# A change to a kernel

A Trainium2 kernel in Tile for eight cores. Each change is traced through the code before it is run; then its result is given, and at the end why.

## The inputs

From the reference program:

~~~python
kernel_name = 'mk_adaln_ffn_d1_seqx_r4_4d2ea3'
~~~

The reference program's inputs, by name, type and shape, before any split over the cores:

~~~text
x: bfloat16 [8, 256, 512]
cond_2048: bfloat16 [8, 512]
L0_cond_W_emb: bfloat16 [512, 1024]
L0_cond_b_emb: bfloat16 [1024]
L0_cond_g_norm: bfloat16 [512]
L0_cond_W_qkv: bfloat16 [512, 1536]
L0_cond_g_q: bfloat16 [32]
L0_cond_g_k: bfloat16 [32]
L0_cond_W_out: bfloat16 [512, 512]
L0_ffn_w1: bfloat16 [1408, 512]
L0_ffn_w2: bfloat16 [512, 1408]
L0_ffn_w3: bfloat16 [1408, 512]
~~~

## The kernel

This version passes the check below. Parts that the changes do not touch are left out, as marked.

~~~python
from contextlib import ExitStack
from concourse import mybir
from concourse.kernels.custom_comms.operand import get_peer_info
from concourse.libnrt import ArmIdentity
BF16 = mybir.dt.bfloat16
F16 = mybir.dt.float16
F32 = mybir.dt.float32
I32 = mybir.dt.int32
ALU = mybir.AluOpType
ACT = mybir.ActivationFunctionType
AX = mybir.AxisListType
ENG = mybir.EngineType
CORES = ("core_a", "core_b", "hbm")
GROUPS = [list(range(8))]
MAGIC = 1536.0
NW = 1408 * 512
SAFE_LOGIT = 70.0
CHUNKS = [(0, 0, 8, 44, 0), (1, 0, 8, 44, 352), (2, 0, 5, 88, 704), (2, 5, 3, 88, 1144)]
PIECES = [(0, slice(0, 256)), (0, slice(256, 512)), (1, slice(0, 256)), (1, slice(256, 512))]
def input_shard_spec():
    return {
        "x": (CORES, None, None),
        "cond_2048": (CORES, None),
        "L0_ffn_w1": (CORES, None),
        "L0_ffn_w2": (CORES, None),
        "L0_ffn_w3": (CORES, None),
    }
def kernel(tc, ins, outs):
# ... lines 29 to 35 left out
    with ExitStack() as stack, tc.sbuf_pool(name="c", bufs=1) as cp, \
# ... lines 37 to 41 left out
        cvec = cp.tile([4, 128], BF16, name="cvec")
        nc.scalar.dma_start(out=cvec[:], in_=cond_d[0].rearrange("(a b) -> a b", b=128))
        x_sb = cp.tile([128, 2, 512], BF16, name="x_sb")
        nc.sync.dma_start(out=x_sb[:], in_=x_d[0].rearrange("(t p) d -> p t d", p=128))
        gvec = cp.tile([12, 128], BF16, name="gvec")
        nc.scalar.dma_start(out=gvec[0:4, :], in_=gn_d[:].rearrange("(a b) -> a b", b=128))
        nc.scalar.dma_start(out=gvec[4:12, :], in_=bemb_d[:].rearrange("(a b) -> a b", b=128))
        wemb = cp.tile([128, 4, 1024], BF16, name="wemb")
# ... lines 50 to 52 left out
        wqkv = cp.tile([128, 4, 1536], BF16, name="wqkv")
        wq_r = wqkv_d[:, :].rearrange("(b p) c -> p b c", p=128)
        def load_qk(h):
            for c in range(2):
                cs = slice(c * 512 + h * 256, c * 512 + h * 256 + 256)
                nc.sync.dma_start(out=wqkv[:, :, cs], in_=wq_r[:, :, cs])
        w13s = cp.tile([88, 2, 2, 512], BF16, name="w13s")
        w2s = cp.tile([64, 1408], BF16, name="w2s")
        load_qk(0)
        nc.sync.dma_start(out=w13s[:, 0], in_=w1_d[:, :].rearrange("(i p) d -> p i d", p=88))
        nc.sync.dma_start(out=w13s[:, 1], in_=w3_d[:, :].rearrange("(i p) d -> p i d", p=88))
        load_qk(1)
        nc.sync.dma_start(out=wqkv[:, :, 1024:1536], in_=wq_r[:, :, 1024:1536])
        w2f = cp.tile([128, 704], BF16, name="w2f")
        wout = cp.tile([128, 4, 512], BF16, name="wout")
        def late_loads():
            nc.gpsimd.dma_start(out=w2f[:], in_=w2_d[:, :].flatten().rearrange("(p f) -> p f", p=128))
            nc.gpsimd.dma_start(out=w2s[:], in_=w2_d[:, :])
            nc.gpsimd.dma_start(out=wout[:], in_=wout_d[:, :].rearrange("(b p) c -> p b c", p=128))
        warm = cp.tile([128, 512], BF16, name="warm")
        nc.vector.memset(warm[:], 0.0)
        onesb = cp.tile([128, 128], BF16, name="onesb")
        nc.vector.memset(onesb[:], 1.0)
        ident = cp.tile([128, 128], BF16, name="ident")
        nc.gpsimd.affine_select(out=ident[:], in_=onesb[:], pattern=[[-1, 128]], compare_op=ALU.is_equal,
                                fill=0.0, base=0, channel_multiplier=1)
        qvec = cp.tile([2, 4, 32], BF16, name="qvec")
        nc.gpsimd.dma_start(out=qvec[0:1], in_=gq_d[None, None, :].broadcast_to([1, 4, 32]))
        nc.gpsimd.dma_start(out=qvec[1:2], in_=gk_d[None, None, :].broadcast_to([1, 4, 32]))
        grow = cp.tile([1, 2, 32], BF16, name="grow")
        nc.gpsimd.dma_start(out=grow[:, 0, :], in_=gq_d[None, :])
        nc.gpsimd.dma_start(out=grow[:, 1, :], in_=gk_d[None, :])
        ones = cp.tile([128, 128], F32, name="ones")
        nc.vector.memset(ones[:], 1.0)
        eps6 = cp.tile([128, 1], F32, name="eps6")
        nc.vector.memset(eps6[:], 1e-6)
        magic = cp.tile([128, 1], F32, name="magic")
        nc.vector.memset(magic[:], MAGIC)
        nmagic = cp.tile([128, 1], F32, name="nmagic")
        nc.vector.memset(nmagic[:], -MAGIC)
        ident16 = cp.tile([128, 128], F16, name="ident16")
        nc.gpsimd.tensor_copy(out=ident16[:], in_=ident[:])
        ind = cp.tile([128, 28], BF16, name="ind")
        nc.vector.memset(ind[:], 0.0)
        e4 = cp.tile([128, 4], BF16, name="e4")
        nc.vector.memset(e4[:], 1.0 / 32)
        e5 = cp.tile([128, 4], BF16, name="e5")
        nc.gpsimd.affine_select(out=e5[:], in_=e4[:], pattern=[[-32, 4]], compare_op=ALU.is_ge,
                                fill=0.0, base=0, channel_multiplier=1)
        nc.gpsimd.affine_select(out=ind[:, 12:16], in_=e5[:], pattern=[[32, 4]], compare_op=ALU.is_ge,
                                fill=0.0, base=31, channel_multiplier=-1)
        ones_big = cp.tile([16, 512], F16, name="ones_big")
        nc.vector.memset(ones_big[:], 1.0)
        bc = cp.tile([16, 4, 4, 32], F16, name="bc")
        nc.gpsimd.affine_select(out=bc[:].rearrange("p a b c -> p (a b) c"),
                                in_=ones_big[:].rearrange("p (a c) -> p a c", c=32),
                                pattern=[[-1, 16], [0, 32]],
                                compare_op=ALU.is_equal, fill=0.0, base=0, channel_multiplier=1)
        sums = cp.tile([128, 3], F32, name="sums")
        nc.vector.memset(sums[:], 0.0)
        v_sb = cp.tile([128, 2, 16, 33], BF16, name="v_sb")
        nc.gpsimd.memset(v_sb[:, :, :, 32:33], 1.0)
        nc.scalar.preload_act_table_set("natural_log_exp_and_others")
        def keep_warm(n, pool=None, tag="s"):
            w_ps = (pool or ps).tile([128, 512], F32, name="w_ps", tag=tag)
            for _ in range(n):
                nc.tensor.matmul(w_ps[:], lhsT=warm[:, 0:128], rhs=warm[:], start=True, stop=True)
        keep_warm(8)
        ssq = cp.tile([128, 2], F32, name="ssq")
        xr = cp.tile([128, 2, 512], BF16, name="xr")
        xrs = cp.tile([128, 2], F32, name="xrs")
        xln = cp.tile([128, 2], F32, name="xln")
        junk = wk.tile([128, 2, 512], BF16, name="junk", tag="junk")
        nc.scalar.activation(out=junk[:, 0, :], in_=x_sb[:, 0, :], func=ACT.Square, accum_out=ssq[:, 0:1])
        nc.vector.scalar_tensor_tensor(out=junk[:, 1, :], in0=x_sb[:, 1, :], scalar=1.0, in1=x_sb[:, 1, :],
                                       op0=ALU.mult, op1=ALU.mult, accum_out=ssq[:, 1:2])
        nc.scalar.activation(out=xln[:], in_=ssq[:], func=ACT.Ln, scale=1.0 / 512, bias=eps6[:])
        nc.scalar.activation(out=xrs[:], in_=xln[:], func=ACT.Exp, scale=-0.5)
        c_ps = pt.tile([128, 4], BF16, name="c_ps", tag="t")
        nc.tensor.transpose(c_ps[:], cvec[:], ident[0:4, 0:4])
        keep_warm(1)
        cond_b = cp.tile([128, 4], BF16, name="cond_b")
        nc.vector.tensor_copy(out=cond_b[:], in_=c_ps[:])
        xT_ps = [pt.tile([128, 4, 128], BF16, name="xT_ps", tag="t") for _ in range(2)]
        xT = cp.tile([128, 4, 256], BF16, name="xT")
        xnT = cp.tile([128, 4, 256], BF16, name="xnT")
        ss_ps = [pq.tile([128, 4], F32, name="ss_ps", tag="q") for _ in range(2)]
        def matvec(i):
            for c in range(4):
                for b in range(4):
                    nc.tensor.matmul(ss_ps[i][:, c:c + 1],
                                     lhsT=wemb[:, b, i * 512 + c * 128:i * 512 + (c + 1) * 128],
                                     rhs=cond_b[:, b:b + 1], start=b == 0, stop=b == 3)
        def xflip(t):
            nc.vector.tensor_scalar(out=xr[:, t, :], in0=x_sb[:, t, :], scalar1=xrs[:, t:t + 1], scalar2=None,
                                    op0=ALU.mult)
            for b in range(4):
                nc.tensor.transpose(xT_ps[t][:, b, :], xr[:, t, b * 128:(b + 1) * 128], ident[:])
            if t == 0:
                nc.scalar.copy(out=xT[:, :, 0:128], in_=xT_ps[0][:])
# ... lines 153 to 159 left out
        g_ps = pt.tile([128, 12], BF16, name="g_ps", tag="t")
        nc.tensor.transpose(g_ps[:], gvec[:], ident[0:12, 0:12])
        gb = cp.tile([128, 12], F32, name="gb")
        nc.vector.tensor_copy(out=gb[:], in_=g_ps[:])
        ss = cp.tile([128, 8], F32, name="ss")
        nc.vector.tensor_tensor(out=ss[:, 0:4], in0=ss_ps[0][:], in1=gb[:, 4:8], op=ALU.add)
        nc.vector.tensor_tensor(out=ss[:, 4:8], in0=ss_ps[1][:], in1=gb[:, 8:12], op=ALU.add)
        a_sc = cp.tile([128, 4], F32, name="a_sc")
        nc.vector.scalar_tensor_tensor(out=a_sc[:], in0=ss[:, 0:4], scalar=1.0, in1=gb[:, 0:4],
                                       op0=ALU.add, op1=ALU.mult)
        q_ps = pt.tile([128, 2], BF16, name="q_ps", tag="t")
        nc.tensor.transpose(q_ps[:], qvec[:].rearrange("p a b -> p (a b)"), ident[0:2, 0:2])
        keep_warm(2)
        for b in range(4):
            nc.vector.tensor_scalar(out=xnT[:, b, :], in0=xT[:, b, :], scalar1=a_sc[:, b:b + 1],
                                    scalar2=ss[:, 4 + b:5 + b], op0=ALU.mult, op1=ALU.add)
        gq_b = cp.tile([128, 2], F32, name="gq_b")
        nc.vector.tensor_copy(out=gq_b[:], in_=q_ps[:])
        gqk = cp.tile([128, 1], F32, name="gqk")
        nc.vector.scalar_tensor_tensor(out=gqk[:], in0=gq_b[:, 0:1], scalar=32 ** -0.5, in1=gq_b[:, 1:2],
                                       op0=ALU.mult, op1=ALU.mult)
        gprod = cp.tile([1, 32], F32, name="gprod")
        gmax = cp.tile([1, 1], F32, name="gmax")
        flag = cp.tile([1, 1], I32, name="flag")
        def flag_of():
            nc.vector.tensor_tensor(out=gprod[:], in0=grow[:, 0, :], in1=grow[:, 1, :], op=ALU.mult)
            nc.vector.tensor_reduce(out=gmax[:], in_=gprod[:], axis=AX.X, op=ALU.max, apply_absolute_value=True)
            nc.vector.tensor_scalar(out=flag[:], in0=gmax[:], scalar1=32 ** 0.5, scalar2=SAFE_LOGIT, op0=ALU.mult,
                                    op1=ALU.is_gt)
        def abs_sum(eng, src, col):
            p, n = src.shape
            if eng is nc.scalar:
                junk2 = wk.tile([128, 1024], BF16, name="junk2", tag="junk2")
                nc.scalar.activation(out=junk2[0:p, 0:n], in_=src, func=ACT.Abs, accum_out=sums[0:p, col:col + 1])
            else:
                eng.tensor_reduce(out=sums[0:p, col:col + 1], in_=src, axis=AX.X, op=ALU.add,
                                  apply_absolute_value=True)
        qk_ps, qk_sb, qkn_sb, rms, rstds, pTs, sq_sb, bc_pss = {}, {}, {}, {}, {}, {}, {}, {}
        o_tok = cp.tile([128, 2, 512], BF16, name="o_tok")
        oT = cp.tile([128, 4, 256], BF16, name="oT")
        def proj(g, h):
            if h == 0:
                if g < 2:
                    qk_ps[g] = pq.tile([128, 512], F32, name="qk_ps", tag="q")[:]
                else:
                    qk_ps[g] = pt.tile([128, 512], F32, name="qk_ps2", tag="t")[:]
            for b in range(4):
                nc.tensor.matmul(qk_ps[g][:, h * 256:(h + 1) * 256],
                                 lhsT=wqkv[:, b, h * 512 + g * 128:h * 512 + (g + 1) * 128],
                                 rhs=xnT[:, b, :], start=b == 0, stop=b == 3)
        def evac(g, eng):
            qk_sb[g] = cp.tile([128, 512], BF16, name=f"qk_sb{g}")
            if eng is nc.scalar:
                nc.scalar.copy(out=qk_sb[g][:], in_=qk_ps[g])
            else:
                nc.vector.tensor_copy(out=qk_sb[g][:], in_=qk_ps[g])
        def squares(g):
            sq_sb[g] = wk.tile([128, 512], BF16, name="sq", tag="sq", bufs=4)
            nc.scalar.activation(out=sq_sb[g][:], in_=qk_ps[g], func=ACT.Square)
        def sumsq(g):
            if g == 0:
                rms[0] = ps.tile([128, 2, 512], F32, name="rms_ps", tag="s")[0:16, 0, 0:256]
            elif g == 2:
                rms[1] = pt.tile([16, 256], F32, name="rms_ps2", tag="t")[:]
            for h in range(2):
                o = 12 - 4 * (2 * h + g % 2)
                nc.tensor.matmul(rms[g // 2], lhsT=ind[:, o:o + 16], rhs=sq_sb[g][:, h * 256:(h + 1) * 256],
                                 start=(g % 2 == 0 and h == 0), stop=(g % 2 == 1 and h == 1))
        def rstd_ln(half):
            rstds["ln", half] = wk.tile([16, 256], F32, name="rln", tag="rln")
            nc.scalar.activation(out=rstds["ln", half][:], in_=rms[half], func=ACT.Ln, bias=eps6[0:16, :])
        def rstd_exp(half):
            rstd = cp.tile([16, 256], F16, name=f"rstd{half}")
            nc.scalar.activation(out=rstd[:], in_=rstds["ln", half][:], func=ACT.Exp, scale=-0.5)
            rstds[half] = rstd
        v_pss = {}
        def vproj(t, bs=(0, 1, 2, 3)):
            if bs[0] == 0:
                v_pss[t] = pt.tile([128, 512], F32, name="v_ps2", tag="t")
            for b in bs:
                nc.tensor.matmul(v_pss[t][:], lhsT=xnT[:, b, t * 128:(t + 1) * 128], rhs=wqkv[:, b, 1024:1536],
                                 start=b == 0, stop=b == 3)
        def vevac(t):
            nc.vector.tensor_copy(out=v_sb[:, t, :, 0:32], in_=v_pss[t][:].rearrange("p (h d) -> p h d", d=32))
        def spread(g):
            bc_ps = pq.tile([128, 512], F32, name="bc_ps", tag="q")
            bc_pss[g] = bc_ps
            for h in range(2):
                nc.tensor.matmul(bc_ps[:, h * 256:(h + 1) * 256],
                                 lhsT=bc[:, 2 * h + g % 2].rearrange("p a b -> p (a b)"), rhs=rstds[g // 2][:],
                                 start=True, stop=True)
        def qknorm(g):
            src, scl = qk_sb[g], bc_pss[g]
            qkn = cp.tile([128, 512], BF16, name=f"qkn{g}")
            qkn_sb[g] = qkn
            nc.vector.scalar_tensor_tensor(out=qkn[:, 0:256], in0=src[:, 0:256], scalar=gqk[:, 0:1],
                                           in1=scl[:, 0:256], op0=ALU.mult, op1=ALU.mult)
            nc.vector.tensor_tensor(out=qkn[:, 256:512], in0=src[:, 256:512], in1=scl[:, 256:512], op=ALU.mult)
        s_pss = {}
        def scores(gs, pr, t):
            s_ps = s_pss[gs, pr, t] = ps.tile([128, 2, 2, 2, 128], F32, name="s_ps", tag="s")
            for n, g in enumerate(gs):
                qkn = qkn_sb[g]
                for kt in range(2):
                    for i in range(2):
                        r = 32 * (2 * pr + i)
                        nc.tensor.matmul(s_ps[:, i, n, kt, :],
                                         lhsT=qkn[r:r + 32, 256 + kt * 128:256 + (kt + 1) * 128],
                                         rhs=qkn[r:r + 32, t * 128:(t + 1) * 128], start=True, stop=True)
        def weigh(gs, pr, t):
            k = len(gs)
            pT = wk.tile([128, 2, k, 2, 128], BF16, name=f"pT{k}", tag=f"pT{k}", bufs=8 if k == 1 else 4)
            nc.scalar.activation(out=pT[:].rearrange("p i a k q -> p i (a k q)"),
                                 in_=s_pss[gs, pr, t][:, :, 0:k].rearrange("p i a k q -> p i (a k q)"), func=ACT.Exp)
            for n, g in enumerate(gs):
                pTs["all", g, pr, t] = pT[:, :, n]
                for i in range(2):
                    for kt in range(2):
                        pTs[g, 2 * pr + i, kt, t] = pT[:, i, n, kt, :]
        o_pss, m_pss = {}, {}
        def pv(t, gs, pool, tag):
            if tag == "s":
                both = pool.tile([128, 2, 512], F32, name="o_ps", tag=tag)
                o_ps = both[:, 0, 0:264].rearrange("p (g j d) -> p g j d", g=2, d=33)
                m_pss[1] = both[:, 1, 0:8].rearrange("p (r f) -> p r f", f=1)
            else:
                o_ps = pool.tile([128, len(gs), 4, 33], F32, name="o_ps", tag=tag)[:]
            o_pss[t, gs] = o_ps
            for k, g in enumerate(gs):
                for j in range(4):
                    for kt in range(2):
                        nc.tensor.matmul(o_ps[:, k, j, 0:33], lhsT=pTs[g, j, kt, t], rhs=v_sb[:, kt, 4 * g + j, :],
                                         start=kt == 0, stop=kt == 1)
        rcs = {}
        def invert(t, gs):
            n = len(gs)
            rcs[t, gs] = wk.tile([128, n, 4, 1], F32, name=f"rc{n}", tag=f"rc{n}")
            nc.vector.reciprocal(out=rcs[t, gs][:], in_=o_pss[t, gs][:, :, :, 32:33])
        def normalise(t, gs):
            o_ps, n = o_pss[t, gs], len(gs)
            if (t, gs) not in rcs:
                invert(t, gs)
            rc = rcs[t, gs]
            nc.vector.tensor_tensor(
                out=o_tok[:, t, gs[0] * 128:(gs[-1] + 1) * 128].rearrange("p (j d) -> p j d", d=32),
                in0=o_ps[:, :, :, 0:32].rearrange("p g j d -> p (g j) d"),
                in1=rc[:].rearrange("p g j o -> p (g j) o").broadcast_to([128, 4 * n, 32]), op=ALU.mult)
        def flip(t, gs, eng=None):
            oT_ps = pt.tile([128, len(gs), 128], BF16, name="oT_ps", tag="t")
            for k, g in enumerate(gs):
                nc.tensor.transpose(oT_ps[:, k, :], o_tok[:, t, g * 128:(g + 1) * 128], ident[:])
            dst = oT[:, gs[0]:gs[-1] + 1, t * 128:(t + 1) * 128]
            if eng is nc.scalar:
                nc.scalar.copy(out=dst, in_=oT_ps[:])
            else:
                nc.vector.tensor_copy(out=dst, in_=oT_ps[:])
        def exp_below_max(t, g, pr, s_ps):
            qkn = qkn_sb[g]
            sv = [x.rearrange("p (k q) -> p k q", k=2) for x in s_ps]
            for kt in range(2):
                for i in range(2):
                    r = 32 * (2 * pr + i)
                    nc.tensor.matmul(sv[i][:, kt, :], lhsT=qkn[r:r + 32, 256 + kt * 128:256 + (kt + 1) * 128],
                                     rhs=qkn[r:r + 32, t * 128:(t + 1) * 128], start=True, stop=True)
            mx = wk.tile([128, 2, 128], BF16, name="mx", tag="mx")
            for i in range(2):
                nc.vector.tensor_reduce(out=mx[:, i], in_=sv[i].rearrange("p k q -> p q k"), axis=AX.X, op=ALU.max)
            mxT = wk.tile([128, 8, 32], BF16, name="mxT", tag="mxT")
            nc.vector.transpose(out=mxT[:].rearrange("p a b -> p (a b)"), in_=mx[:].rearrange("p a b -> p (a b)"))
            m4 = wk.tile([128, 8], BF16, name="m4", tag="m4")
            nc.vector.tensor_reduce(out=m4[:], in_=mxT[:], axis=AX.X, op=ALU.max)
            for h in (64, 32):
                up_half = wk.tile([64, 8], BF16, name="up_half", tag="up_half")
                nc.vector.tensor_copy(out=up_half[0:h, :], in_=m4[h:2 * h, :])
                nc.vector.tensor_tensor(out=m4[0:h, :], in0=m4[0:h, :], in1=up_half[0:h, :], op=ALU.max)
            mrep = wk.tile([128, 8, 32], BF16, name="mrep", tag="mrep")
            for b in range(4):
                nc.vector.tensor_copy(out=mrep[32 * b:32 * b + 32], in_=m4[0:32, :, None].broadcast_to([32, 8, 32]))
            mrow = wk.tile([128, 2, 1, 128], BF16, name="mrow", tag="mrow")
            nc.vector.transpose(out=mrow[:].rearrange("p i o q -> p (i o q)"),
                                in_=mrep[:].rearrange("p a b -> p (a b)"))
            low = wk.tile([128, 2, 2, 128], F32, name="low", tag="low")
            for i in range(2):
                nc.vector.tensor_tensor(out=low[:, i], in0=sv[i], in1=mrow[:, i].broadcast_to([128, 2, 128]),
                                        op=ALU.subtract)
            nc.scalar.activation(out=pTs["all", g, pr, t], in_=low[:], func=ACT.Exp)
        def max_fallback(t):
            with tc.If(unsafe > 0, preferred_fallthrough_block=False):
                s_ps = [(pt if t else pq).tile([128, 256], F32, name="sm_ps", tag="t" if t else "q")[:]
                        for _ in range(2)]
                for g in range(4):
                    for pr in range(2):
                        exp_below_max(t, g, pr, s_ps)
        pay13 = [cp.tile([128, 2, 2, 4, 44], BF16, name="pay130"), cp.tile([128, 2, 4, 88], BF16, name="pay131")]
        pay2 = cp.tile([128, 11, 64], BF16, name="pay2")
        wall13 = [cp.tile([128, 8, 2, 4, n], BF16, name=f"wall13{i}") for i, n in enumerate((44, 44, 88))]
        wall2 = cp.tile([128, 8, 11, 64], BF16, name="wall2")
        mean = cp.tile([128, 4], F32, name="mean")
        nmean = cp.tile([128, 4], F32, name="nmean")
        rmean = cp.tile([128, 4], F32, name="rmean")
        every = [cp.tile([128, 8, n], F32, name=f"every{n}") for n in (2, 1)]
        wqs = {}
        def send_sums(i):
            src = sums[:, 0:2] if i == 0 else sums[:, 2:3]
            inc = cc.remote_dma_broadcast_einops(every[i][:], src, remote_sem=cc.sems[4 + i],
                                                 repeat="R p f -> S p R f")
            cc.wait_inc(cc.sems[4 + i], inc, acquire=[every[i][:]])
        def means_sum(i):
            if i == 0:
                m_pss[i] = pt.tile([128, 8, 2], F32, name="m_ps", tag="t")[:]
            nc.tensor.matmul(m_pss[i], lhsT=ones[:], rhs=every[i][:], start=True, stop=True)
        def means(i):
            cs = slice(0, 2) if i == 0 else slice(2, 3)
            if i == 0:
                means_sum(i)
            m_ps = m_pss[i]
            nc.vector.tensor_reduce(out=mean[:, cs], in_=m_ps.rearrange("p r f -> p f r"), axis=AX.X, op=ALU.add)
            nc.vector.tensor_scalar(out=mean[:, cs], in0=mean[:, cs], scalar1=1.0 / NW, scalar2=1e-5, op0=ALU.mult,
                                    op1=ALU.max)
            nc.vector.tensor_scalar(out=nmean[:, cs], in0=mean[:, cs], scalar1=-1.0, scalar2=None, op0=ALU.mult)
            nc.vector.reciprocal(out=rmean[:, cs], in_=mean[:, cs])
        wcls = {}
        def wclip13(i, w):
            if w == 0:
                wcls[i] = wk.tile([88, 2, 512], BF16, name="wcl", tag="wcl")
                wqs[i] = wk.tile([88, 2, 512], F16, name="wq", tag="wq")
            nc.vector.tensor_scalar(out=wcls[i][:, w], in0=w13s[:, w, i], scalar1=mean[0:88, w:w + 1],
                                    scalar2=nmean[0:88, w:w + 1], op0=ALU.min, op1=ALU.max)
        def wround13(i, w, eng):
            eng.tensor_scalar(out=wqs[i][:, w], in0=wcls[i][:, w], scalar1=rmean[0:88, w:w + 1],
                              scalar2=MAGIC, op0=ALU.mult, op1=ALU.add)
        wt_pss = {}
        def wflip13(i):
            wt_ps = wt_pss[i] = pt.tile([128, 2, 4, 88], F16, name="wt_ps", tag="t")
            for w in range(2):
                for b in range(4):
                    nc.tensor.transpose(wt_ps[:, w, b, :], wqs[i][:, w, b * 128:(b + 1) * 128], ident16[0:88, 0:88])
        def wevac13(i, eng):
            wt_ps = wt_pss[i]
            if i == 0:
                dst = pay13[0][:].rearrange("p q w b c -> p q (w b) c")
                src = wt_ps[:].rearrange("p w b (q c) -> p q (w b) c", q=2)
            else:
                dst, src = (z[:].rearrange("p w b c -> p (w b c)") for z in (pay13[1], wt_ps))
            if eng is nc.scalar:
                nc.scalar.activation(out=dst, in_=src, func=ACT.Identity, bias=nmagic[:])
            else:
                nc.vector.tensor_scalar(out=dst, in0=src, scalar1=MAGIC, scalar2=None, op0=ALU.subtract)
        def wquant2():
            wcl2 = cp.tile([64, 1408], BF16, name="wcl2")
            wq2 = cp.tile([64, 2, 8, 88], F16, name="wq2")
            nc.vector.tensor_scalar(out=wcl2[:], in0=w2s[:], scalar1=mean[0:64, 2:3], scalar2=nmean[0:64, 2:3],
                                    op0=ALU.min, op1=ALU.max)
            cl = wcl2[:].rearrange("p (r i c) -> p i r c", i=2, c=88)
            for dst, src in ((wq2[:, 0].rearrange("p r (a c) -> p (r a c)", c=44).rearrange(
                    "p (q r c) -> p q r c", q=2, c=44), cl[:, 0].rearrange("p r (q c) -> p q r c", c=44)),
                    (wq2[:, 1], cl[:, 1])):
                nc.gpsimd.tensor_scalar(out=dst, in0=src, scalar1=rmean[0:64, 2:3], scalar2=MAGIC, op0=ALU.mult,
                                        op1=ALU.add)
            wqs[2] = wq2
        def wflip2():
            wt_ps = pt.tile([128, 11, 64], F16, name="wt2_ps", tag="t")
            src = wqs[2][:].rearrange("p i r c -> p (i r c)")
            for j in range(11):
                nc.tensor.transpose(wt_ps[:, j, :], src[:, j * 128:(j + 1) * 128], ident16[0:64, 0:64])
            nc.scalar.activation(out=pay2[:].rearrange("p j c -> p (j c)"), in_=wt_ps[:].rearrange("p j c -> p (j c)"),
                                 func=ACT.Identity, bias=nmagic[:])
        walls = (*wall13, wall2)
        def send_weight(*ks):
            for k in ks:
                src = (pay13[0][:, 0], pay13[0][:, 1], pay13[1][:], pay2[:])[k]
                dst = walls[k]
                pat = "p r j c -> p r (j c)" if k == 3 else "p r w b c -> p r (w b c)"
                inc = cc.remote_dma_broadcast_einops(dst[:].rearrange(pat), src.rearrange(pat.replace(" r", "")),
                                                     remote_sem=cc.sems[k], repeat="R p f -> S p R f")
                cc.wait_inc(cc.sems[k], inc, acquire=[dst[:]])
        fins = [cp.tile([128, cs.stop - cs.start], BF16, name=f"fin{k}") for k, (_, cs) in enumerate(PIECES)]
        st = [dict(), dict()]
        def outproj(t, i, gs):
            tk = slice(t * 128, (t + 1) * 128)
            if gs[0] == 0:
                if t == 0 and i:
                    y_ps = ps.tile([128, 2, 512], F32, name="y_ps", tag="s")[:, 0, 0:256]
                else:
                    y_ps = pq.tile([128, 256], F32, name="y_ps", tag="q")[:]
                st[t]["y", i] = y_ps
            y_ps = st[t]["y", i]
            for g in gs:
                own = g // 2 == i
                res = y_ps[:, (g % 2) * 128:(g % 2 + 1) * 128]
                if own and g == 3:
                    nc.tensor.matmul(res, lhsT=oT[:, g, tk], rhs=ident[:], start=False, stop=False,
                                     skip_group_check=True)
                nc.tensor.matmul(y_ps, lhsT=oT[:, g, tk], rhs=wout[:, g, i * 256:(i + 1) * 256], start=g == 0,
                                 stop=g == 3)
                if own and g < 3:
                    nc.tensor.matmul(res, lhsT=oT[:, g, tk], rhs=ident[:], start=False, stop=False,
                                     skip_group_check=True)
        def yquant(t):
            y_ps = [st[t]["y", i] for i in range(2)]
            am = wk.tile([128, 2], F32, name="am", tag="am")
            nc.vector.tensor_reduce(out=am[:, 0:1], in_=y_ps[0], axis=AX.X, op=ALU.max, apply_absolute_value=True)
            top = wk.tile([128, 1], F32, name="top", tag="top")
            nc.vector.tensor_scalar(out=top[:], in0=am[:, 0:1], scalar1=1e-5, scalar2=None, op0=ALU.max)
            nc.vector.tensor_reduce(out=am[:, 1:2], in_=y_ps[1], axis=AX.X, op=ALU.max, apply_absolute_value=True)
            dq = wk.tile([128, 1], F32, name="dq", tag="dq")
            nc.vector.tensor_scalar(out=dq[:], in0=am[:, 1:2], scalar1=top[:], scalar2=1.0 / 127, op0=ALU.max,
                                    op1=ALU.mult)
            sc = wk.tile([128, 1], F32, name="sc", tag="sc")
            nc.vector.reciprocal(out=sc[:], in_=dq[:])
            yq = [wk.tile([128, 256], F16, name=f"yq{i}", tag=f"yq{i}") for i in range(2)]
# ... lines 471 to 473 left out
            c13 = wk.tile([128, 2], F32, name="c13", tag="c13")
            nc.vector.tensor_scalar(out=c13[:], in0=mean[:, 0:2], scalar1=dq[:], scalar2=None, op0=ALU.mult)
            st[t].update(c13=c13, yq=yq)
        def floor_of(t):
            c13 = st[t]["c13"]
            floor = wk.tile([128, 2], F32, name="floor", tag="floor")
            nc.vector.reciprocal(out=floor[:, 0:1], in_=c13[:, 1:2])
            nc.vector.tensor_scalar(out=floor[:, 1:2], in0=floor[:, 0:1], scalar1=1e-5 / 127, scalar2=None,
                                    op0=ALU.mult)
            st[t].update(floor=floor)
        def yflip(t):
            yq = st[t]["yq"]
            xq = [wk.tile([128, 2, 128], BF16, name=f"xq{i}", tag=f"xq{i}") for i in range(2)]
            yT_ps = pt.tile([128, 4, 128], F16, name="yT_ps", tag="t")
            for b in range(4):
                nc.tensor.transpose(yT_ps[:, b, :], yq[b // 2][:, (b % 2) * 128:(b % 2 + 1) * 128], ident16[:])
            st[t]["yT"] = yT_ps
            st[t]["xq"] = xq
        def yevac(t):
            xq = st[t]["xq"]
            for i in range(2):
                nc.vector.tensor_scalar(out=xq[i][:], in0=st[t]["yT"][:, 2 * i:2 * i + 2, :], scalar1=MAGIC,
                                        scalar2=127.0, op0=ALU.subtract, op1=ALU.min)
            hh = wk.tile([128, 1409], F32, name="hh", tag="hh")
            hm = wk.tile([128, 4], F32, name="hm", tag="hm")
            st[t].update(hh=hh, hm=hm)
        def up(t, c):
            s = st[t]
            xq = s["xq"]
            k, r0, nr, width, _ = CHUNKS[c]
            h_ps = ps.tile([128, 2, 512], F32, name="h_ps", tag="s")
            for w in range(2):
                for b in range(4):
                    nc.tensor.matmul(h_ps[:, w, 0:nr * width].rearrange("p (r c) -> p r c", r=nr), lhsT=xq[b // 2][:, b % 2, :],
                                     rhs=wall13[k][:, r0:r0 + nr, w, b, :], start=b == 0, stop=b == 3)
            s["h", c] = h_ps
        def up_post(t, c):
            s = st[t]
            c13, hh, hm, h_ps = s["c13"], s["hh"], s["hm"], s["h", c]
            _, _, nr, width, lo = CHUNKS[c]
            n = nr * width
            sg = wk.tile([128, 440], F32, name="sg", tag="sg")
            nc.scalar.activation(out=sg[:, 0:n], in_=h_ps[:, 0, 0:n], func=ACT.Silu, scale=c13[:, 0:1])
            nc.vector.tensor_tensor(out=hh[:, lo:lo + n], in0=h_ps[:, 1, 0:n], in1=sg[:, 0:n], op=ALU.mult)
        def up_max(t, c):
            hh, hm = st[t]["hh"], st[t]["hm"]
            _, _, nr, width, lo = CHUNKS[c]
            n = nr * width
            last = c == 3
            nc.vector.tensor_reduce(out=hm[:, c:c + 1], in_=hh[:, lo:lo + n + last], axis=AX.X, op=ALU.max,
                                    apply_absolute_value=True)
            if c == 2:
                nc.vector.tensor_reduce(out=hh[:, 1408:1409], in_=hm[:, 0:3], axis=AX.X, op=ALU.max)
        def hscale(t):
            s = st[t]
            hd = wk.tile([128, 1], F32, name="hd", tag="hd")
            nc.vector.tensor_scalar(out=hd[:], in0=s["hm"][:, 3:4], scalar1=1.0 / 127, scalar2=s["floor"][:, 1:2],
                                    op0=ALU.mult, op1=ALU.max)
            hf = wk.tile([128, 1], F32, name="hf", tag="hf")
            nc.vector.reciprocal(out=hf[:], in_=hd[:])
            hq = wk.tile([128, 1408], F16, name="hq", tag="hq")
            hT = wk.tile([128, 11, 128], BF16, name="hT", tag="hT")
            s.update(hd=hd, hf=hf, hq=hq, hT=hT)
        def hround(t, eng, lo, hi):
            hq, hh, hf = st[t]["hq"], st[t]["hh"], st[t]["hf"]
            if eng is nc.scalar:
                nc.scalar.activation(out=hq[:, lo:hi], in_=hh[:, lo:hi], func=ACT.Identity, scale=hf[:],
                                     bias=magic[:])
            else:
                nc.vector.tensor_scalar(out=hq[:, lo:hi], in0=hh[:, lo:hi], scalar1=hf[:], scalar2=MAGIC,
                                        op0=ALU.mult, op1=ALU.add)
        def outscale(t):
            ho = wk.tile([128, 1], F32, name="ho", tag="ho")
            nc.vector.tensor_scalar(out=ho[:], in0=st[t]["hd"][:], scalar1=st[t]["c13"][:, 1:2],
                                    scalar2=mean[:, 2:3], op0=ALU.mult, op1=ALU.mult)
            st[t]["ho"] = ho
        def hflip(t, lo, hi, pool=None, tag="t"):
            hq, hT = st[t]["hq"], st[t]["hT"]
            hT_ps = (pool or pt).tile([128, 4, 128], F16, name="hT_ps", tag=tag)
            for j in range(lo, hi):
                nc.tensor.transpose(hT_ps[:, j - lo, :], hq[:, j * 128:(j + 1) * 128], ident16[:])
            nc.vector.tensor_scalar(out=hT[:, lo:hi, :], in0=hT_ps[:, 0:hi - lo, :], scalar1=MAGIC,
                                    scalar2=127.0, op0=ALU.subtract, op1=ALU.min)
        def down(t, lo, hi, cs=slice(0, 512)):
            if lo == 0:
                st[t]["o2", cs.start] = pq.tile([128, 512], F32, name="o2_ps", tag="q")
            rs = slice(cs.start // 64, cs.stop // 64)
            for j in range(lo, hi):
                nc.tensor.matmul(st[t]["o2", cs.start][:, cs].rearrange("p (r c) -> p r c", c=64),
                                 lhsT=st[t]["hT"][:, j, :], rhs=wall2[:, rs, j, :], start=j == 0, stop=j == 10)
        def finish(k, off_dve=False):
            t, cs = PIECES[k]
            if off_dve:
                od = wk.tile([128, 256], F32, name="od", tag="od")
                nc.scalar.activation(out=od[:], in_=st[t]["o2", cs.start][:, cs], func=ACT.Identity,
                                     scale=st[t]["ho"][:])
                nc.gpsimd.tensor_tensor(out=fins[k][:], in0=od[:], in1=x_sb[:, t, cs], op=ALU.add)
                return
            nc.vector.scalar_tensor_tensor(out=fins[k][:], in0=st[t]["o2", cs.start][:, cs], scalar=st[t]["ho"][:],
                                           in1=x_sb[:, t, cs], op0=ALU.mult, op1=ALU.add)
        cc = stack.enter_context(tc.collective(
            replica_groups=GROUPS, shared_outs=[w[:] for w in (*walls, *every)], sems=6))
        proj(0, 0)
        proj(0, 1)
        flag_of()
        abs_sum(nc.scalar, w13s[:, 0].rearrange("p i d -> p (i d)"), 0)
        abs_sum(nc.vector, w13s[:, 1].rearrange("p i d -> p (i d)"), 1)
        send_sums(0)
        late_loads()
        squares(0)
        proj(1, 0)
        proj(1, 1)
        evac(0, nc.vector)
        sumsq(0)
        squares(1)
        evac(1, nc.vector)
        proj(2, 0)
        sumsq(1)
        rstd_ln(0)
        rstd_exp(0)
        proj(2, 1)
        squares(2)
        evac(2, nc.vector)
        proj(3, 0)
        spread(0)
        spread(1)
        proj(3, 1)
        squares(3)
        qknorm(0)
        qknorm(1)
        sumsq(2)
        scores((0,), 0, 0)
        scores((0,), 1, 0)
        weigh((0,), 0, 0)
        sumsq(3)
        rstd_ln(1)
        weigh((0,), 1, 0)
        rstd_exp(1)
        evac(3, nc.vector)
        scores((1,), 0, 0)
        weigh((1,), 0, 0)
        scores((1,), 1, 0)
        weigh((1,), 1, 0)
        vproj(0, (0, 1))
        spread(2)
        spread(3)
        abs_sum(nc.vector, w2f[:], 2)
        send_sums(1)
        qknorm(2)
        qknorm(3)
        vproj(0, (2, 3))
        scores((0, 1), 0, 1)
        weigh((0, 1), 0, 1)
        vproj(1, (0, 1))
        for g in (2, 3):
            for pr in range(2):
                scores((g,), pr, 0)
                weigh((g,), pr, 0)
            if g == 2:
                vproj(1, (2, 3))
        vevac(0)
        vevac(1)
        means(0)
        for w in range(2):
            wclip13(0, w)
            wround13(0, w, nc.vector)
        scores((0, 1), 1, 1)
        unsafe = nc.values_load_multi_w_load_instructions(
            flag[0:1, 0:1], engines=[ENG.PE, ENG.Activation, ENG.DVE], min_val=0, max_val=1)[1][0]
        max_fallback(0)
        weigh((0, 1), 1, 1)
        pv(0, (0, 1), pt, "t")
        pv(0, (2, 3), pq, "q")
        wflip13(0)
        wevac13(0, nc.scalar)
        send_weight(0, 1)
        scores((2, 3), 0, 1)
        weigh((2, 3), 0, 1)
        invert(0, (0, 1))
        normalise(0, (0, 1))
        normalise(0, (2, 3))
        wclip13(1, 0)
        wround13(1, 0, nc.gpsimd)
        flip(0, (0, 1))
        wclip13(1, 1)
        wround13(1, 1, nc.gpsimd)
        flip(0, (2, 3))
        outproj(0, 0, (0, 1))
        outproj(0, 1, (0, 1))
        scores((2, 3), 1, 1)
        weigh((2, 3), 1, 1)
        outproj(0, 0, (2, 3))
        outproj(0, 1, (2, 3))
        max_fallback(1)
        wflip13(1)
        pv(1, (0, 1), pq, "q")
        pv(1, (2, 3), ps, "s")
        yquant(0)
        wevac13(1, nc.scalar)
        send_weight(2)
        yflip(0)
        means_sum(1)
# ... lines 676 to 679 left out
        normalise(1, (2, 3))
        means(1)
        nc.scalar.preload_act_table_set("silu_and_others")
        up(0, 0)
# ... lines 684 to 741 left out
        gats = [cp.tile([128, 8, cs.stop - cs.start], BF16, name=f"gat{k}") for k, (_, cs) in enumerate(PIECES)]
# ... lines 743 to 762 left out
~~~

## The check

Each version is built for the chip and then run in the instruction-level simulator with its race detector on. The run must end, and the outputs must be finite and agree with the reference within bounds. A version can fail by a data race, a semaphore race, a deadlock, NaN or inf, wrong values, a read of memory that it has not written, or a refusal by the build. The simulator fills memory that was never written with NaN and refuses most reads of bytes that still belong to an earlier tile. Tile gives a tile its slot at its first write; tiles of one tag take their slots in the order in which the code first writes them, while other ready work may be reordered; a deadlock over slots is found when the kernel is built.

## Change 1, to the kernel above

~~~diff
--- before.py
+++ after.py
@@ -94,12 +94,20 @@
         nc.gpsimd.tensor_copy(out=ident16[:], in_=ident[:])
         ind = cp.tile([128, 28], BF16, name="ind")
         nc.vector.memset(ind[:], 0.0)
+        e128 = cp.tile([128, 4, 32], BF16, name="e128")
+        nc.vector.memset(e128[:], 1.0 / 32)
         e4 = cp.tile([128, 4], BF16, name="e4")
         nc.vector.memset(e4[:], 1.0 / 32)
         e5 = cp.tile([128, 4], BF16, name="e5")
         nc.gpsimd.affine_select(out=e5[:], in_=e4[:], pattern=[[-32, 4]], compare_op=ALU.is_ge,
                                 fill=0.0, base=0, channel_multiplier=1)
         nc.gpsimd.affine_select(out=ind[:, 12:16], in_=e5[:], pattern=[[32, 4]], compare_op=ALU.is_ge,
+                                fill=0.0, base=31, channel_multiplier=-1)
+        e6 = cp.tile([128, 4, 32], BF16, name="e6")
+        nc.gpsimd.affine_select(out=e6[:], in_=e128[:], pattern=[[-32, 4], [0, 32]], compare_op=ALU.is_ge,
+                                fill=0.0, base=0, channel_multiplier=1)
+        blk = cp.tile([128, 4, 32], BF16, name="blk")
+        nc.gpsimd.affine_select(out=blk[:], in_=e6[:], pattern=[[32, 4], [0, 32]], compare_op=ALU.is_ge,
                                 fill=0.0, base=31, channel_multiplier=-1)
         ones_big = cp.tile([16, 512], F16, name="ones_big")
         nc.vector.memset(ones_big[:], 1.0)
@@ -192,8 +200,8 @@
                 junk2 = wk.tile([128, 1024], BF16, name="junk2", tag="junk2")
                 nc.scalar.activation(out=junk2[0:p, 0:n], in_=src, func=ACT.Abs, accum_out=sums[0:p, col:col + 1])
             else:
-                eng.tensor_reduce(out=sums[0:p, col:col + 1], in_=src, axis=AX.X, op=ALU.add,
-                                  apply_absolute_value=True)
+                nc.vector.tensor_reduce(out=sums[0:p, col:col + 1], in_=src, axis=AX.X, op=ALU.add,
+                                        apply_absolute_value=True)
         qk_ps, qk_sb, qkn_sb, rms, rstds, pTs, sq_sb, bc_pss = {}, {}, {}, {}, {}, {}, {}, {}
         o_tok = cp.tile([128, 2, 512], BF16, name="o_tok")
         oT = cp.tile([128, 4, 256], BF16, name="oT")
@@ -213,21 +221,33 @@
                 nc.scalar.copy(out=qk_sb[g][:], in_=qk_ps[g])
             else:
                 nc.vector.tensor_copy(out=qk_sb[g][:], in_=qk_ps[g])
-        def squares(g):
+        def squares(g, eng):
+            sq_sb[g] = wk.tile([128, 512], BF16, name="sq", tag="sq", bufs=4)
+            eng.tensor_tensor(out=sq_sb[g][:], in0=qk_sb[g][:], in1=qk_sb[g][:], op=ALU.mult)
+        def direct_squares(g):
             sq_sb[g] = wk.tile([128, 512], BF16, name="sq", tag="sq", bufs=4)
             nc.scalar.activation(out=sq_sb[g][:], in_=qk_ps[g], func=ACT.Square)
+        def direct_ln(g):
+            if g == 0:
+                rstds["ms"] = ps.tile([128, 2, 512], F32, name="ms_ps", tag="s")
+            ms_ps = rstds["ms"][:, g, :]
+            nc.tensor.matmul(ms_ps, lhsT=blk[:].rearrange("p a b -> p (a b)"), rhs=sq_sb[g][:], start=True,
+                             stop=True)
+            rstds["ln", g] = wk.tile([128, 512], F32, name="dln", tag="dln")
+            nc.scalar.activation(out=rstds["ln", g][:], in_=ms_ps, func=ACT.Ln, bias=eps6[:])
+        def direct_exp(g):
+            rstds["d", g] = wk.tile([128, 512], F32, name="drs", tag="drs")
+            nc.scalar.activation(out=rstds["d", g][:], in_=rstds["ln", g][:], func=ACT.Exp, scale=-0.5)
         def sumsq(g):
-            if g == 0:
-                rms[0] = ps.tile([128, 2, 512], F32, name="rms_ps", tag="s")[0:16, 0, 0:256]
-            elif g == 2:
-                rms[1] = pt.tile([16, 256], F32, name="rms_ps2", tag="t")[:]
+            if g == 2:
+                rms[1] = pt.tile([16, 256], F32, name="rms_ps", tag="t")
             for h in range(2):
                 o = 12 - 4 * (2 * h + g % 2)
-                nc.tensor.matmul(rms[g // 2], lhsT=ind[:, o:o + 16], rhs=sq_sb[g][:, h * 256:(h + 1) * 256],
-                                 start=(g % 2 == 0 and h == 0), stop=(g % 2 == 1 and h == 1))
+                nc.tensor.matmul(rms[1][:], lhsT=ind[:, o:o + 16], rhs=sq_sb[g][:, h * 256:(h + 1) * 256],
+                                 start=(g == 2 and h == 0), stop=(g == 3 and h == 1))
         def rstd_ln(half):
             rstds["ln", half] = wk.tile([16, 256], F32, name="rln", tag="rln")
-            nc.scalar.activation(out=rstds["ln", half][:], in_=rms[half], func=ACT.Ln, bias=eps6[0:16, :])
+            nc.scalar.activation(out=rstds["ln", half][:], in_=rms[half][:], func=ACT.Ln, bias=eps6[0:16, :])
         def rstd_exp(half):
             rstd = cp.tile([16, 256], F16, name=f"rstd{half}")
             nc.scalar.activation(out=rstd[:], in_=rstds["ln", half][:], func=ACT.Exp, scale=-0.5)
@@ -235,21 +255,21 @@
         v_pss = {}
         def vproj(t, bs=(0, 1, 2, 3)):
             if bs[0] == 0:
-                v_pss[t] = pt.tile([128, 512], F32, name="v_ps2", tag="t")
+                v_pss[t] = (pt if t else pq).tile([128, 512], F32, name="v_ps2", tag="t" if t else "q")
             for b in bs:
                 nc.tensor.matmul(v_pss[t][:], lhsT=xnT[:, b, t * 128:(t + 1) * 128], rhs=wqkv[:, b, 1024:1536],
                                  start=b == 0, stop=b == 3)
         def vevac(t):
             nc.vector.tensor_copy(out=v_sb[:, t, :, 0:32], in_=v_pss[t][:].rearrange("p (h d) -> p h d", d=32))
         def spread(g):
-            bc_ps = pq.tile([128, 512], F32, name="bc_ps", tag="q")
+            bc_ps = (pq if g == 2 else pt).tile([128, 512], F32, name="bc_ps", tag="q" if g == 2 else "t")
             bc_pss[g] = bc_ps
             for h in range(2):
                 nc.tensor.matmul(bc_ps[:, h * 256:(h + 1) * 256],
                                  lhsT=bc[:, 2 * h + g % 2].rearrange("p a b -> p (a b)"), rhs=rstds[g // 2][:],
                                  start=True, stop=True)
         def qknorm(g):
-            src, scl = qk_sb[g], bc_pss[g]
+            src, scl = (qk_ps[g], rstds["d", g]) if g < 2 else (qk_sb[g], bc_pss[g])
             qkn = cp.tile([128, 512], BF16, name=f"qkn{g}")
             qkn_sb[g] = qkn
             nc.vector.scalar_tensor_tensor(out=qkn[:, 0:256], in0=src[:, 0:256], scalar=gqk[:, 0:1],
@@ -268,7 +288,7 @@
                                          rhs=qkn[r:r + 32, t * 128:(t + 1) * 128], start=True, stop=True)
         def weigh(gs, pr, t):
             k = len(gs)
-            pT = wk.tile([128, 2, k, 2, 128], BF16, name=f"pT{k}", tag=f"pT{k}", bufs=8 if k == 1 else 4)
+            pT = wk.tile([128, 2, k, 2, 128], BF16, name=f"pT{k}", tag=f"pT{k}", bufs=12 if k == 1 else 2)
             nc.scalar.activation(out=pT[:].rearrange("p i a k q -> p i (a k q)"),
                                  in_=s_pss[gs, pr, t][:, :, 0:k].rearrange("p i a k q -> p i (a k q)"), func=ACT.Exp)
             for n, g in enumerate(gs):
@@ -345,7 +365,7 @@
             nc.scalar.activation(out=pTs["all", g, pr, t], in_=low[:], func=ACT.Exp)
         def max_fallback(t):
             with tc.If(unsafe > 0, preferred_fallthrough_block=False):
-                s_ps = [(pt if t else pq).tile([128, 256], F32, name="sm_ps", tag="t" if t else "q")[:]
+                s_ps = [pt.tile([128, 256], F32, name="sm_ps", tag="t")[:]
                         for _ in range(2)]
                 for g in range(4):
                     for pr in range(2):
@@ -390,7 +410,7 @@
                               scalar2=MAGIC, op0=ALU.mult, op1=ALU.add)
         wt_pss = {}
         def wflip13(i):
-            wt_ps = wt_pss[i] = pt.tile([128, 2, 4, 88], F16, name="wt_ps", tag="t")
+            wt_ps = wt_pss[i] = (pt if i else pq).tile([128, 2, 4, 88], F16, name="wt_ps", tag="t" if i else "q")
             for w in range(2):
                 for b in range(4):
                     nc.tensor.transpose(wt_ps[:, w, b, :], wqs[i][:, w, b * 128:(b + 1) * 128], ident16[0:88, 0:88])
@@ -573,82 +593,77 @@
                                            in1=x_sb[:, t, cs], op0=ALU.mult, op1=ALU.add)
         cc = stack.enter_context(tc.collective(
             replica_groups=GROUPS, shared_outs=[w[:] for w in (*walls, *every)], sems=6))
+        def attend(gs, pr, t):
+            scores(gs, pr, t)
+            weigh(gs, pr, t)
+        abs_sum(nc.scalar, w13s[:, 0].rearrange("p i d -> p (i d)"), 0)
         proj(0, 0)
         proj(0, 1)
+        direct_squares(0)
+        proj(1, 0)
+        direct_ln(0)
+        proj(1, 1)
+        abs_sum(nc.vector, w13s[:, 1].rearrange("p i d -> p (i d)"), 1)
         flag_of()
-        abs_sum(nc.scalar, w13s[:, 0].rearrange("p i d -> p (i d)"), 0)
-        abs_sum(nc.vector, w13s[:, 1].rearrange("p i d -> p (i d)"), 1)
         send_sums(0)
         late_loads()
-        squares(0)
-        proj(1, 0)
-        proj(1, 1)
-        evac(0, nc.vector)
-        sumsq(0)
-        squares(1)
-        evac(1, nc.vector)
+        direct_exp(0)
+        direct_squares(1)
         proj(2, 0)
-        sumsq(1)
-        rstd_ln(0)
-        rstd_exp(0)
         proj(2, 1)
-        squares(2)
+        direct_ln(1)
+        direct_exp(1)
+        qknorm(0)
         evac(2, nc.vector)
+        squares(2, nc.vector)
         proj(3, 0)
-        spread(0)
-        spread(1)
         proj(3, 1)
-        squares(3)
-        qknorm(0)
+        attend((0,), 0, 0)
+        attend((0,), 1, 0)
+        evac(3, nc.vector)
+        squares(3, nc.vector)
         qknorm(1)
+        vproj(0, (0, 1))
         sumsq(2)
-        scores((0,), 0, 0)
-        scores((0,), 1, 0)
-        weigh((0,), 0, 0)
+        attend((0,), 0, 1)
+        attend((0,), 1, 1)
         sumsq(3)
         rstd_ln(1)
-        weigh((0,), 1, 0)
         rstd_exp(1)
-        evac(3, nc.vector)
-        scores((1,), 0, 0)
-        weigh((1,), 0, 0)
-        scores((1,), 1, 0)
-        weigh((1,), 1, 0)
-        vproj(0, (0, 1))
+        vproj(0, (2, 3))
+        attend((1,), 0, 0)
+        attend((1,), 1, 0)
+        means(0)
         spread(2)
         spread(3)
-        abs_sum(nc.vector, w2f[:], 2)
-        send_sums(1)
+        wclip13(0, 0)
+        wround13(0, 0, nc.gpsimd)
+        wclip13(0, 1)
+        wround13(0, 1, nc.gpsimd)
+        vproj(1, (0, 1))
+        attend((1,), 0, 1)
         qknorm(2)
+        vproj(1, (2, 3))
+        attend((2,), 0, 0)
+        attend((2,), 1, 0)
         qknorm(3)
-        vproj(0, (2, 3))
-        scores((0, 1), 0, 1)
-        weigh((0, 1), 0, 1)
-        vproj(1, (0, 1))
-        for g in (2, 3):
-            for pr in range(2):
-                scores((g,), pr, 0)
-                weigh((g,), pr, 0)
-            if g == 2:
-                vproj(1, (2, 3))
+        wflip13(0)
+        attend((3,), 0, 0)
+        attend((3,), 1, 0)
         vevac(0)
         vevac(1)
-        means(0)
-        for w in range(2):
-            wclip13(0, w)
-            wround13(0, w, nc.vector)
-        scores((0, 1), 1, 1)
+        scores((1,), 1, 1)
         unsafe = nc.values_load_multi_w_load_instructions(
             flag[0:1, 0:1], engines=[ENG.PE, ENG.Activation, ENG.DVE], min_val=0, max_val=1)[1][0]
         max_fallback(0)
-        weigh((0, 1), 1, 1)
+        wevac13(0, nc.scalar)
+        send_weight(0, 1)
+        weigh((1,), 1, 1)
         pv(0, (0, 1), pt, "t")
         pv(0, (2, 3), pq, "q")
-        wflip13(0)
-        wevac13(0, nc.scalar)
-        send_weight(0, 1)
-        scores((2, 3), 0, 1)
-        weigh((2, 3), 0, 1)
+        attend((2, 3), 0, 1)
+        abs_sum(nc.vector, w2f[:], 2)
+        send_sums(1)
         invert(0, (0, 1))
         normalise(0, (0, 1))
         normalise(0, (2, 3))
@@ -660,8 +675,7 @@
         flip(0, (2, 3))
         outproj(0, 0, (0, 1))
         outproj(0, 1, (0, 1))
-        scores((2, 3), 1, 1)
-        weigh((2, 3), 1, 1)
+        attend((2, 3), 1, 1)
         outproj(0, 0, (2, 3))
         outproj(0, 1, (2, 3))
         max_fallback(1)
~~~

### Trace

1. Hunks, in order.
 - Constants: `e128`, `e6`, `blk`, each `[128, 4, 32]` BF16 in pool `cp`, from one memset and two `affine_select`.
 - `abs_sum`: the else branch names `nc.vector`.
 - `squares` takes an engine and reads `qk_sb`; `direct_squares`, `direct_ln`, `direct_exp` are new, with tags `sq` for the first, `s` and `dln` for the second, `drs` for the third; `sumsq` and `rstd_ln` serve half 1 only.
 - `vproj(0)` moves to tag `q`; `spread(3)` to `t`; `qknorm` for g < 2 reads `qk_ps` and `drs`.
 - `pT1` gets 12 buffers, `pT2` gets 2.
 - `max_fallback` takes both tiles from `t`; `wflip13(0)` moves to `q`.
 - Main sequence: new order, with single-head-group attention for g 0 and 1 at t = 1, and `send_sums(1)` after `send_weight(0, 1)`.

2. Does `blk` hold the right matrix? The first select keeps 1/32 where p - 32a >= 0, the second where 31 + 32a - p >= 0; the `[0, 32]` term adds nothing. So column 32a + c is 1/32 on partitions 32a to 32a+31. `ms_ps` then holds the mean square of each row's own 32-row block, replicated over that block. `Ln` with `eps6[:]`, then `Exp` with scale -0.5, gives the inverse RMS. The old path gave the same number through `ind`, `rstd` and `bc`. All three tiles are in SBUF, legal for GpSimd, and each is written whole before its reader.

3. `direct_ln` output: `rstds["ms"][:, g, :]` is 512 F32, 2048 bytes, exactly one bank. g = 0 and g = 1 occupy different banks of the tile, each with `start=True, stop=True`; neither clears the other's bits. The tile is made at g = 0 and last read by the `Ln` of g = 1.

4. `qknorm(0)`: in0 is `qk_ps[0]`, PSUM F32, in1 is `drs`, SBUF F32, scalar `gqk` SBUF. The Trainium skill's PSUM page allows a VectorE instruction one tensor input from PSUM; there is one here. For g = 2, 3 in0 is `qk_sb` and in1 is `bc_ps`, also one. `squares(2, nc.vector)` reads `qk_sb[2]` twice from the same start partition, after `evac(2, nc.vector)` wrote it.

5. Do names still resolve? `rms[1]` is now a tile and both users index it with `[:]`. `rms[0]` and `rstds[0]` have no remaining reader: `rstd_ln` and `rstd_exp` are called with 1, `spread` with 2 and 3. The `sumsq` flags: g=2,h=0 starts; g=3,h=1 stops. Offsets run 12, 4, 8, 0, so `ind[:, o:o + 16]` ends at 28 at most.

6. Tag `q`. The bufs line is left out, but two `ss_ps` and then `qk_ps` 0 and 1 are held together, so count two slots. After `ss_ps`: `qk_ps[0]`, `qk_ps[1]`, held to `qknorm(0)` and `qknorm(1)`. Next is `v_ps2` for t = 0, at `vproj(0, (0, 1))`, after both `qknorm` calls. `bc_ps` of g = 2 takes the other. `wt_ps` of i = 0 comes next: `v_ps2` is still held, but `qknorm(2)` precedes `wflip13(0)` and frees `bc_ps`. `pv(0, (2, 3), pq, "q")` needs a third: `vevac(0)` has freed `v_ps2`. Then `y_ps` of i = 0 needs `wt_ps` freed by `wevac13(0, nc.scalar)`, earlier in the code. `pv(1, (0, 1), pq, "q")` follows `normalise(0, (2, 3))`.

7. Tag `t`, also two slots. `qk_ps2` for g = 2, then g = 3. `rms_ps` follows `evac(2)`. `m_ps` follows `evac(3)`. `bc_ps` of g = 3 follows `rstd_ln(1)`, which frees `rms_ps`. `v_ps2` of t = 1 follows the reduce in `means(0)`. At `max_fallback(0)` two are wanted at once: `qknorm(3)` freed one and `vevac(1)` the other, both before it. `pv(0, (0, 1), pt, "t")` comes after the block. At `max_fallback(1)`, `normalise(0, (0, 1))` and the evacuations of both flips are earlier.

8. Tag `s`: `ms_ps` is free after `direct_ln(1)`, before the first `attend`. Each `attend` weighs at once. `scores((1,), 1, 1)` holds one slot across the conditional; its `weigh` follows before `attend((2, 3), 0, 1)`. Later `y_ps` of i = 1 holds one, `attend((2, 3), 1, 1)` uses and frees the other, and `pv(1, (2, 3), ps, "s")` gets it.

9. Are there enough `pT` tiles? Singles: g 0 has four, g 1 has four, g 2 and g 3 two each: 12. Pairs: `(2, 3)` with pr 0 and 1 at t = 1: 2. No tile is recycled, so none can wait on `pv`. Bytes: 12·1024 + 2·2048 = 16384, equal to 8·1024 + 4·2048. `dln` and `drs` add 2 KiB per buffer, the constants 768 bytes; `qk_sb0` and `qk_sb1` drop 2 KiB. Growth is small.

10. Do both fallbacks find their targets? t = 0 needs `pTs["all", g, pr, 0]` for all eight pairs: all are attended as singles before it. t = 1 needs g 0 by singles, g 1 by `attend((1,), 0, 1)` and `weigh((1,), 1, 1)`, and the pairs of `(2, 3)`, all before `max_fallback(1)`. The interior of `exp_below_max` is unchanged; its inputs keep their shapes.

11. Could `drs` stall with one buffer? `direct_exp(1)` would wait for `qknorm(0)`, which needs only `direct_exp(0)`, `qk_ps[0]` and `gqk`. No cycle arises. `dln` of g = 0 is read by `direct_exp(0)` before `direct_ln(1)`.

12. Cross-core order: `means(0)` reads `every[0]` after `send_sums(0)`, whose sources precede it. Moving `send_sums(1)` behind `send_weight(0, 1)` leaves sems 4, 5, 0 and 1 separate. Every core runs the same order and no weight payload needs the second mean. `means_sum(1)` still follows `send_sums(1)`. `wround13(0, w, nc.gpsimd)` touches SBUF alone, after `means(0)` wrote `rmean`.

13. Row tiles: `s_ps[:, i, n, kt, :]` puts each i in its own bank, so the two row groups of one `scores` never share one; the next tile on that slot waits for the `Exp` reader.

14. Weighing: no fault was found. The riskiest new access is the pair of `sm_ps` tiles in `t` at `max_fallback(0)`, closed by `qknorm(3)` and `vevac(1)` placed before it. A pass is expected, with residual doubt over left-out pool sizes.

Verdict before the run: it passes the check (chance of passing: 83 in 100).

### Result

The version passed the check.

## Why change 1 passed

A near version deadlocked:

~~~text
concourse.bass_interp.DeadlockException: Deadlock detected!
Tile sm_ps_526 (needed by I-525, BassTileConditionalBlock from kernel.py::367) is waiting for a slot of tag 'q' of pool 'pq' (bufs=2); only 1 of that tag's slots is held (by wt_ps_483), but this control-flow block can't start until as many are free as its body uses.
If the tiles on a line above must be live at the same time, raise bufs= for their tag or give some of them another tag.
Core 0, ins I-752, InstActivation from kernel.py::425 deadlocked waiting for instruction I-525, BassTileConditionalBlock from kernel.py::367 to start in instruction I-752
[cut]
~~~

From that version to this one:

~~~diff
--- before.py
+++ after.py
@@ -366,5 +366,5 @@
         def max_fallback(t):
             with tc.If(unsafe > 0, preferred_fallthrough_block=False):
-                s_ps = [(pt if t else pq).tile([128, 256], F32, name="sm_ps", tag="t" if t else "q")[:]
+                s_ps = [pt.tile([128, 256], F32, name="sm_ps", tag="t")[:]
                         for _ in range(2)]
                 for g in range(4):
~~~

The delicate place is `max_fallback(0)`, whose body makes two `sm_ps` tiles. By the message, a control-flow block cannot start until as many slots of a tag are free as its body uses.

In the near version these two came from tag 'q' of `pq` at t = 0, with bufs=2. `wflip13(0)` had already put `wt_ps` there, and `wevac13(0, nc.scalar)` reads that tile only after the block. So one slot stayed held, the block needed both, and the evacuation stood behind the block. The message names `sm_ps_526`, `wt_ps_483` and the block I-525; the waiting I-752, an InstActivation, is likely that evacuation.

The line `s_ps = [pt.tile([128, 256], F32, name="sm_ps", tag="t")[:]` takes `wt_ps` out of the count. In tag `t`, the last tiles before the first block are `bc_ps` of g = 3 and `v_ps2` of t = 1; their last readers, `qknorm(3)` and `vevac(1)`, both stand before it. `pv(0, (0, 1), pt, "t")` comes after. At `max_fallback(1)` the earlier `t` tiles are likewise read out first, and `wflip13(1)` comes later. The kernel before the change took `wt_ps` from tag `t` and wrote `wflip13(0)` after `max_fallback(0)`; the last `q` tiles before that block were `bc_ps` of g = 2 and 3, read by `qknorm(2)` and `qknorm(3)` ahead of it, so `q` was safe there.

On a chip. No chip run of this version is shown, and a pass in the simulator leaves that open.

The trace in hindsight. The forecast was right. Step 7 decided it, naming `qknorm(3)` and `vevac(1)` as the lines that free tag `t` before the block; step 14 rightly ranked that access riskiest. Step 6 followed `wt_ps` in `q` but did not note that it stays held across `max_fallback(0)`.

Step 12 is false in "no weight payload needs the second mean": `wquant2` uses `mean[0:64, 2:3]`, and `wflip2` makes `pay2` from its result. It holds for the payloads of `send_weight(0, 1)`.

Steps 6 and 7 guessed two slots; the message confirms bufs=2 for `pq`, while the count for `t` rests on a left-out line. The pass settles the doubt over pool sizes for the build.

To carry over. When a tile's first write is moved ahead of a Tile conditional block and its last read stays behind it, check that the block's body does not need that tile's slot: by the message, the block starts only when as many slots of the tag are free as its body uses.
